# A change to a kernel

A Trainium2 kernel in raw Bass. Each change is traced through the code before it is run; then its result is given, and at the end why.

## The inputs

The reference program's inputs, by name, type and shape:

~~~text
x: float32 [3125, 256]
src: int32 [100000]
dst: int32 [100000]
edge_attr_64: float32 [100000, 64]
edge_type_16: int32 [100000]
edge_weight1: float32 [100000, 1]
L0_gnn_W1: float32 [320, 256]
L0_gnn_b1: float32 [256]
L0_gnn_W2: float32 [256, 256]
L0_gnn_b2: float32 [256]
L0_gnn_Wg: float32 [320, 256]
L0_gnn_bg: float32 [256]
L0_gnn_gamma: float32 [256]
L0_gnn_beta: float32 [256]
L0_mix_W_qk: float32 [2, 256, 256]
L0_mix_b_qk: float32 [2, 256]
L0_mix_W_v: float32 [256, 256]
L0_mix_b_v: float32 [256]
L0_mix_gamma: float32 [256]
L0_mix_beta: float32 [256]
L0_ffn_router_w: float32 [8, 256]
L0_ffn_w1: float32 [8, 256, 256]
L0_ffn_b1: float32 [8, 256]
L0_ffn_w2: float32 [8, 256, 256]
L0_ffn_b2: float32 [8, 256]
L1_gnn_weight: float32 [16, 256, 256]
L1_mix_Wq: float32 [256, 256]
L1_mix_Wkv: float32 [512, 256]
L1_mix_Wproj: float32 [256, 256]
L1_mix_bproj: float32 [256]
L1_ffn_W_gat: float32 [256, 16]
L1_ffn_att_src: float32 [4, 4]
L1_ffn_att_dst: float32 [4, 4]
L1_ffn_b_gat: float32 [16]
L1_ffn_ln_gamma: float32 [16]
L1_ffn_ln_beta: float32 [16]
L1_ffn_W1: float32 [4, 256, 512]
L1_ffn_b1: float32 [4, 512]
L1_ffn_W2: float32 [4, 512, 256]
L1_ffn_b2: float32 [4, 256]
L1_ffn_edge_index: int32 [2, 65536]
~~~

## The kernel

This version passes the check below. Parts that the changes do not touch are left out, as marked.

~~~python
import concourse.bass as bass
from concourse import mybir
from contextlib import ExitStack
F32, F32R, I32 = mybir.dt.float32, mybir.dt.float32r, mybir.dt.int32
ALU, ACT = mybir.AluOpType, mybir.ActivationFunctionType
AX = mybir.AxisListType
NODES, D, EDGES, DE = 3125, 256, 100000, 64
TP = 125
NT = NODES // TP
GROUP = 5
KB = D // 128
HALVES = ((0, 313), (313, 312))
GC = GROUP * TP
ET = 128
SUP = 4
ES = ET * SUP
NSUP = -(-EDGES // ES)
NET = NSUP * SUP
RELS, HEADS, HD = 16, 8, 32
WIN = 64
FAR_WIN = 512
# ... lines 22 to 24 left out
E0, E1 = 8, 4
F1 = 2 * D
GE, GSUP = 65536, 65536 // (128 * 4)
GH = 4
# ... lines 29 to 31 left out
class Chain:
    def __init__(self, eng, sem, base=0):
        self.eng, self.sem, self.base, self.n = eng, sem, base, 0
    def __call__(self, ins):
        self.n += 1
        ins.then_inc(self.sem, 1)
        self.eng.wait_ge(self.sem, self.base + self.n)
def bc(ap, dim, n):
    a = ap.unsqueeze(dim)
    shape = list(a.shape)
    shape[dim] = n
    return a.broadcast_to(shape)
# ... lines 44 to 46 left out
class Core:
    def __init__(self, nc, ctx, ins, out):
        self.nc, self.ctx, self.i, self.out = nc, ctx, ins, out
        self.live = []
        self.X = self.sb("X", [TP, NT, D])
        self.C = self.sb("C", [TP, NT, D])
        self.CT = self.sb("CT", [128, KB, NODES])
        self.big = self.sb("big", [128, 21504])
        self.ident = self.sb("ident", [128, 128])
        self.same_head = self.sb("same_head", [128, 128])
        self.mix = self.sb("mix", [128, KB, D])
# ... lines 58 to 63 stand in the diff
        self.kv = self.big[0:TP, 0:NT * 514].rearrange("p (t n) -> p t n", t=NT)
        self.sq = self.big[0:TP, 0:NT * D].rearrange("p (t n) -> p t n", t=NT)
        self.wt = self.big[:, 12864:12864 + 8192].rearrange("p (b n) -> p b n", b=KB)
        self.ready = nc.alloc_semaphore("constants_ready")
        self.psum = ctx.enter_context(nc.psum_tensor("psum", [128, 8, 512], F32))
        self.ps = [self.psum[:, i, :] for i in range(8)]
        self.table0 = nc.dram_tensor("table0", (NODES, 2 * D), F32, kind="Internal").ap()
        self.table1 = nc.dram_tensor("table1", (NODES * RELS, D), F32, kind="Internal").ap()
# ... lines 72 to 77 stand in the diff
        self.live.append(self.nc.alloc_semaphore(name))
        return self.live[-1]
# ... lines 80 to 83 left out
    def fence(self, eng):
        eng.wait_ge(self.ready, 1)
def stage_constants(c):
    nc = c.nc
    made, x_in = c.sem("const_steps"), c.sem("x_loaded")
    with nc.Block() as block:
# ... lines 90 to 95 left out
        def _(pool):
            step = Chain(pool, made)
            step(pool.memset(c.ident[:, :], 0.0))
            step(pool.affine_select(out=c.ident[:, :], in_=c.ident[:, :], compare_op=ALU.not_equal, fill=1.0,
                                    base=0, pattern=[[-1, 128]], channel_multiplier=1))
# ... lines 101 to 106 stand in the diff
                step(pool.memset(c.same_head[h * HD:(h + 1) * HD, h * HD:(h + 1) * HD], 1.0))
            pool.sem_inc(c.ready, 1)
# ... lines 109 to 120 left out
        do(do.eng.scalar_tensor_tensor(out=self.var, in0=self.gap, scalar=D / 4.0, in1=self.var, op0=ALU.mult, op1=ALU.add))
# ... lines 122 to 124 left out
        return do.eng.scalar_tensor_tensor(out=self.shift, in0=self.mean, scalar=-1.0, in1=self.rstd, op0=ALU.mult,
                                           op1=ALU.mult)
def stage_norm(c, tag, groups, keep):
    nc = c.nc
    ctx = ExitStack()
    with ctx:
# ... lines 131 to 137 left out
        rows = c.sb(tag + "rows", [TP, 2, max(width // 2, 1)], ctx=ctx)
        loads = [(g["w"], g["w_in"]) for g in groups] + [(g["bias"], g["bias_in"]) for g in groups if g["bias"] is not None]
# ... lines 140 to 146 left out
        w_in, dve_step = c.sem(tag + "w_in"), c.sem(tag + "dve_step")
        var_ready, std_ready, c_ready = c.sem(tag + "var"), c.sem(tag + "std"), c.sem(tag + "c_ready")
        staged, kept = c.sem(tag + "staged"), c.sem(tag + "kept")
        turned, unturned = c.sem(tag + "turned"), c.sem(tag + "unturned")
# ... lines 151 to 154 left out
        begun = c.sem(tag + "begun_storing")
# ... lines 156 to 169 left out
        def evac(eng, k, u, mine):
            t = k * GROUP + u
            col = 0
            for i, g in enumerate(groups):
                n = g["n"]
                if who[i][0] == mine:
# ... lines 176 to 190 left out
                    elif g["bias"] is not None:
                        ins = eng.tensor_tensor(dst, src, g["bias"], ALU.add)
# ... lines 193 to 296 left out
class Attention:
# ... lines 298 to 303 left out
        def sb(name, shape):
            return c.sb(tag + name, shape, ctx=ctx)
# ... lines 306 to 308 left out
        self.inv, self.at = sb("inv", [128, KB, N]), sb("at", [128, KB, N])
        self.loaded, self.q_in, self.low_ready, self.exp_ready, self.q_ready = (
            c.sem(tag + n) for n in ("loaded", "q_in", "low", "exp", "q_ready"))
        self.ctx_ready, self.at_ready, self.out_ready, self.halfway, self.added, self.part = (
            c.sem(tag + n) for n in ("ctx", "at", "out", "halfway", "added", "part"))
# ... lines 314 to 319 left out
        c, (h0, n), i = self.c, HALVES[h], g * 2 + h
# ... lines 321 to 347 left out
    def on_vector(self, dve, step, g, h, before):
        c, (h0, n), i = self.c, HALVES[h], g * 2 + h
        col = g * GC + h0
        low, q, inv, at = (a[:, :, 0:n] for a in (self.low, self.q, self.inv, self.at))
# ... lines 352 to 361 left out
        elif step in ("invert0", "invert1"):
# ... lines 363 to 368 left out
        else:
            dve.wait_ge(self.out_ready, i + 1)
            before()
            for b in range(KB):
                cols = c.agg[:, b, bass.ds(col, n)]
                c.fence(dve)
                ins = dve.scalar_tensor_tensor(out=cols, in0=c.ps[b][:, 0:n], scalar=self.bp[:, b:b + 1], in1=cols,
# ... lines 376 to 388 left out
        def sb(name, shape, dt=F32):
            return c.sb(tag + name, shape, dt, ctx=ctx)
        base_i, base_f = sb("base_i", [128, NSUP], I32), sb("base_f", [128, NSUP])
        src_i, rel = sb("src_i", [128, NET], I32), sb("rel", [128, NET])
        dst_i, neg = sb("dst_i", [128, NET], I32), sb("neg", [128, NET])
        far, far_i, most = sb("far", [1, 1]), sb("far_i", [1, 1], I32), sb("most", [128, 1])
        idx = sb("idx", [128, 2, SUP], I32)
        G = c.big[:, KB * AGGW:KB * AGGW + 2 * SUP * W].rearrange("p (j q w) -> p j q w", j=2, q=SUP)
        near_hot = sb("near_hot", [128, 2, WIN])
# ... lines 398 to 403 left out
        loads = [(base_i[:, :], c.i["dst_base"]), (src_i[:, :], c.i["src_t"]), (dst_i[:, :], c.i["dst_t"])]
# ... lines 405 to 415 left out
        loaded, prep, maxed, turned, flag, zeroed, first_done, cut = (
            c.sem(tag + n) for n in ("loaded", "prep", "maxed", "max_turned", "flag", "zeroed", "first_done", "cut"))
# ... lines 418 to 494 left out
            def step(k, u):
                for ahead, part in ((1, turn), (-2, total), (0, core), (3, edge_part)):
                    a = at(k, u + ahead)
                    if a:
                        part(a)
            loop(step)(pe)
        def act_pass(act, s, p):
            def step(k, u):
                a = at(k, u + 1)
                if not a:
                    return
                k, u, i, sp_, j, q = a
                act.wait_ge(s["z_turned"], p * NET + i + 3)
                act.wait_ge(s["core_ready"], p * NET + i + 1)
                act.activation(hT_hi[:, u % 2, :, :].rearrange("p b n -> p (b n)"),
                               c.ps[2 + u % 2][:, 0:KB * 128], ACT.Relu).then_inc(s["h_rounded"], 1)
                act.wait_ge(s["zs_ready"], p * NET + i + 2 * SUP + 1)
                act.wait_ge(s["msg_ready"], p * NET + i + 1)
                act.activation(gate[:, u % 2, :], Z[:, u % 2, D:2 * D], ACT.Sigmoid).then_inc(s["gate_ready"], 1)
                if q == SUP - 1 and not (isinstance(k, int) and sp_ + 2 >= NSUP):
                    rounded(sp_ + 2, j, k + 1)
# ... lines 516 to 523 left out
            def indices(sup, j):
                c.fence(dve)
                dve.tensor_copy(idx[:, j, :], src_i[:, bass.ds(sup * SUP, SUP)]).then_inc(s["idx_ready"], 1)
# ... lines 527 to 574 left out
            def step(k, u):
                for ahead, part in ((-1, message), (2, whole_row), (-1, hot), (1, hidden_lo)):
                    a = at(k, u + ahead)
                    if a:
                        part(a)
                a = at(k, u)
                if a and a[5] == SUP - 1 and not (isinstance(a[0], int) and a[3] + 2 >= NSUP):
                    attr_lo(a[3] + 2, a[4])
                a = at(k, u - 3)
                if a and a[5] == SUP - 1:
                    add_window(a)
# ... lines 586 to 613 left out
                    dve.sem_inc(s["h_ready"], 2)
# ... lines 615 to 678 left out
        def sb(name, shape, dt=F32):
            return c.sb(tag + name, shape, dt, ctx=ctx)
        base_i, base_f = sb("base_i", [128, NSUP], I32), sb("base_f", [128, NSUP])
        src_i, rel = sb("src_i", [128, NET], I32), sb("rel", [128, NET])
        dst_i, neg = sb("dst_i", [128, NET], I32), sb("neg", [128, NET])
        type_i, norm = sb("type_i", [128, NET], I32), sb("norm", [128, NET])
        far, far_i, most = sb("far", [1, 1]), sb("far_i", [1, 1], I32), sb("most", [128, 1])
        idx = sb("idx", [128, RING, SUP], I32)
# ... lines 687 to 690 left out
        near_hot = sb("near_hot", [128, HOTS, SUP, WIN])
# ... lines 692 to 695 left out
        loads = [(base_i[:, :], c.i["dst_base"]), (src_i[:, :], c.i["src_t"]), (dst_i[:, :], c.i["dst_t"]),
                 (type_i[:, :], c.i["type_t"]), (norm[:, :], c.i["norm_t"])]
        attention = Attention(c, tag + "t_", ctx)
        loaded, prep, maxed, turned, flag, zeroed, first_done = (
            c.sem(tag + n) for n in ("loaded", "prep", "maxed", "max_turned", "flag", "zeroed", "first_done"))
# ... lines 701 to 762 left out
            def step(k, v, beside=None):
                a = at(k, v)
                if a:
                    total(a, beside)
# ... lines 767 to 771 left out
            def indices(sup, j):
                c.fence(dve)
                dve.tensor_copy(idx[:, j, :], src_i[:, bass.ds(sup * SUP, SUP)]).then_inc(s["idx_ready"], 1)
# ... lines 775 to 784 left out
                dve.tensor_tensor(made, made, bc(norm[:, at_sup], 2, width), ALU.mult).then_inc(s["hot_ready"], 1)
# ... lines 786 to 797 left out
            def step(k, v, beside=None):
                a = at(k, v + 1)
                if a:
                    hots(a)
                if beside:
                    for q in range(SUP // 2):
                        beside(q)
                a = at(k, v - 1)
                if a:
                    add_window(a)
                if beside:
                    for q in range(SUP // 2, SUP):
                        beside(q)
# ... lines 811 to 886 left out
        def sb(name, shape, dt=F32):
            return c.sb(tag + name, shape, dt, ctx=ctx)
# ... lines 889 to 897 left out
        top_ready, turned, diag_ready, spread = (c.sem(tag + n) for n in ("top", "turned", "diag", "spread"))
# ... lines 899 to 1022 left out
        folded, staged, turned, unturned, step_ready, var_ready, std_ready, loaded = (
            c.sem(tag + n) for n in ("folded", "staged", "turned", "unturned", "step", "var", "std", "loaded"))
# ... lines 1025 to 1103 left out
        self.hot = [c.sb(tag + f"hot{i}", [TP, NT, n], ctx=ctx) for i in range(2)]
# ... lines 1105 to 1148 left out
def stage_experts(c, tag, n_exp, F, out):
    nc = c.nc
    ctx = ExitStack()
    FB = F // 128
    NG = NT // GROUP
    UNITS = 2 * NG
    H = len(HALVES) * FB
    with ctx:
        def sb(name, shape, dt=F32):
            return c.sb(tag + name, shape, dt, ctx=ctx)
        w1, w2 = sb("w1", [128, 2, KB, F]), sb("w2", [128, 2, FB, D])
        b1, b2 = sb("b1", [128, 2, FB]), sb("b2", [TP, 2, D])
        tmp = sb("tmp", [TP, 2, D])
        hid = c.big[:, 0:2 * FB * GC].rearrange("p (j f n) -> p j f n", j=2, f=FB)
        w_in = [c.sem(tag + f"w_in{j}") for j in range(2)]
        h_psum, h_ready, y_psum, y_half, y_added = (c.sem(tag + n) for n in ("h_psum", "h_ready", "y_psum", "y_half", "y_added"))
        n_body = n_exp // 2
        with nc.Block() as block:
# ... lines 1167 to 1224 left out
            def _(act):
                act.sem_inc(h_ready, 4)
                with act.Fori(0, n_body) as b:
                    for v in range(UNITS):
# ... lines 1229 to 1231 left out
                        for h0, cols in HALVES:
                            for f in range(FB):
                                act.wait_ge(h_psum, (b * UNITS + v) * H + n + 1)
                                act.activation(hid[:, v % 2, f, h0:h0 + cols], c.ps[n % 4][:, 0:cols], ACT.Gelu,
                                               bias=b1[:, j, f:f + 1]).then_inc(h_ready, 1)
# ... lines 1237 to 1268 left out
def stage_router_and_experts(c, tag, F):
    nc = c.nc
    ctx = ExitStack()
    CH = GH + GH * E1
    BODY = 2 * SUP
    NB = GSUP // 2
    ROW_SLOTS = 4
# ... lines 1276 to 1278 left out
    with ctx:
        def sb(name, shape, dt=F32):
            return c.sb(tag + name, shape, dt, ctx=ctx)
        def heads(ap):
            return ap.rearrange("p t (h e) -> p t h e", h=GH)
        rows_s, rows_d = sb("rows_s", [TP, NT, CH]), sb("rows_d", [TP, NT, 2 * GH])
        att = sb("att", [TP, 5, GH * E1])
        t16, agg = sb("t16", [TP, NT, 16]), sb("agg", [TP, NT, 16])
        ends, ends_t, ends_d, ends_all = sb("ends", [TP, 2 * GH]), sb("ends_t", [2 * GH, 1]), sb("ends_d", [2 * GH, 2 * GH]), sb("ends_all", [TP, 2 * GH])
        low, high, mid = sb("low", [TP, NT, GH]), sb("high", [TP, NT, GH]), sb("mid", [TP, NT, GH])
# ... lines 1289 to 1299 stand in the diff
        H = len(HALVES) * FB
        SLOTS = (0, 1, 0, 1, 2)
        STEPS = 6
# ... lines 1303 to 1313 stand in the diff
        def leaky(do, dve, out, x):
            do(dve.scalar_tensor_tensor(out=out, in0=x, scalar=0.2, in1=x, op0=ALU.mult, op1=ALU.max))
        with nc.Block() as block:
            @block.sync
            def _(sp):
                for dst, src in loads:
                    sp.dma_start(dst, src).then_inc(loaded, 16)
                sp.wait_ge(tables, 1)
# ... lines 1322 to 1328 stand in the diff
                do = Chain(dve, steps)
                for n, out in ((0, a_src), (1, a_dst)):
# ... lines 1331 to 1347 left out
                do(dve.tensor_tensor(ends[:, 0:GH], ends_all[:, 0:GH], ends_all[:, GH:2 * GH], ALU.add))
                do(dve.tensor_reduce(far[:, 0:1], ends[0:1, 0:GH], AX.X, ALU.max))
# ... lines 1350 to 1362 stand in the diff
            def _(pe):
                pe.wait_ge(ends_ready, 1)
                pe.transpose(c.ps[0][0:2 * GH, 0:TP], ends[:, :], c.ident[0:TP, 0:TP]).then_inc(turned, 1)
# ... lines 1366 to 1372 stand in the diff
                        n = p * GSUP + k * ROW_SLOTS + j
                        pool.wait_ge(s["idx_ready"], n + 1)
                        pool.wait_ge(s["R_ready"], n + 1)
                        pool.sem_inc(s["begun"], 1)
                        for q in range(SUP):
                            pool.indirect_dma_start(S[:, j, q, :], None, c.gsrc,
                                                    bass.IndirectOffsetOnAxis(idx[:, j, 0, q:q + 1], 0)).then_inc(
# ... lines 1380 to 1383 left out
            def dve_pass(dve, p, turn, g):
                def indices(k, j):
                    c.fence(dve)
                    dve.tensor_copy(idx[:, j, 0, :], src_i[:, bass.ds((k * ROW_SLOTS + j) * SUP, SUP)]).then_inc(s["idx_half"], 1)
                    c.fence(dve)
                    dve.tensor_copy(idx[:, j, 1, :], dst_i[:, bass.ds((k * ROW_SLOTS + j) * SUP, SUP)]).then_inc(s["idx_ready"], 1)
# ... lines 1390 to 1408 stand in the diff
                    dve.wait_ge(s["spread_ready"], n * SUP + 1)
                    dve.tensor_copy(R[:, j % 2, :, 0:GH], w[:, j % 2, :, :]).then_inc(s["R_half"], 1)
                    dve.tensor_tensor(R[:, j % 2, :, GH:CH].rearrange("p q (h e) -> p q h e", h=GH),
                                      S[:, j, :, GH:CH].rearrange("p q (h e) -> p q h e", h=GH),
                                      bc(w[:, j % 2, :, :], 3, E1), ALU.mult).then_inc(s["R_ready"], 1)
                def hots(k, j):
                    for q in range(SUP):
                        i = p * GSUP * SUP + (k * ROW_SLOTS + j) * SUP + q
                        at = (k * ROW_SLOTS + j) * SUP + q
                        dve.wait_ge(s["tile_used"], i + 1)
                        if q == 0:
# ... lines 1420 to 1429 stand in the diff
                    weighted(k, j)
                    if not last:
                        indices(k + 1, j)
                    if not (last and j == ROW_SLOTS - 1):
                        logits(*((k, j + 1) if j + 1 < ROW_SLOTS else (k + 1, 0)))
                    hots(k, j)
# ... lines 1436 to 1443 left out
            def pe_pass(pe, p):
                def body(k, first, last):
                    for u in range(BODY):
# ... lines 1447 to 1465 stand in the diff
            with eng.If(more > 0):
                work(eng)
        with nc.Block() as block:
# ... lines 1469 to 1483 left out
                            pool.sem_inc(s["begun"], 1)
# ... lines 1485 to 1489 left out
                    pe.sem_inc(s["tile_used"], 2)
# ... lines 1491 to 1495 left out
            def _(dve):
                def work(dve):
# ... lines 1498 to 1505 left out
                    dve.sem_inc(s["R_ready"], ROW_SLOTS)
                    dve.sem_inc(s["spread_ready"], 1)
# ... lines 1508 to 1513 left out
                        dve.wait_ge(s["tile_used"], (p + 1) * GSUP * SUP + 2)
# ... lines 1515 to 1532 left out
                    do = Chain(dve, step, ROUNDS * PER + first.n)
# ... lines 1534 to 1542 stand in the diff
        w1_in, w2_in, zeroed, h_psum, h_ready, y_psum, y_kept, Y_in = (
            c.sem(tag + n) for n in ("w1_in", "w2_in", "zeroed", "h_psum", "h_ready", "y_psum", "y_kept", "Y_in"))
# ... lines 1545 to 1573 left out
        def sp_experts(sp):
            load_w1(sp, 0)
            load_w2(sp, 0)
            def expert(e, more):
                for g in range(NG):
# ... lines 1579 to 1586 left out
                    for a, b in ROWS:
                        c.fence(sp)
                        sp.dma_start(c.experts[bass.ds(e, 1), g * GC:(g + 1) * GC].rearrange("a (t p) d -> p (a t) d", p=TP)[a:b],
                                     y[a:b, SLOTS[g], :, :]).then_inc(y_stored[SLOTS[g]], 16)
            with sp.Fori(0, E1 - 1) as e:
                expert(e, True)
            expert(E1 - 1, False)
            for j in range(3):
                sp.wait_ge(y_stored[j], 32 * (E1 * USES[j] + 1))
            for e in range(E1):
                for a, b in ROWS:
                    sp.dma_start(Y[e][a:b, :, :], c.experts[e].rearrange("(t p) d -> p t d", p=TP)[a:b]).then_inc(Y_in, 16)
        def pe_experts(pe):
            def hidden(e, g, n):
                f, h = h_list[n]
# ... lines 1602 to 1610 stand in the diff
                if q == 0:
# ... lines 1612 to 1619 stand in the diff
                                     stop=(f == FB - 1))
                last.then_inc(y_psum, 1)
            def do_step(n, e, g, step):
                work = []
                if e is not None:
                    ahead, q = pieces(step)
                    if after(e, g):
# ... lines 1627 to 1645 stand in the diff
                f, h = h_list[n]
                h0, cols = HALVES[h]
                if g == 0 and n == 0:
                    act.wait_ge(w1_in, (e + 1) * 32)
# ... lines 1650 to 1668 stand in the diff
                        for m in made:
# ... lines 1670 to 1679 stand in the diff
            def _(sp):
                def work(sp):
                    sp.dma_start(gdst_v, rows_d[:, :, :]).then_inc(guarded, 16)
                    sp.wait_ge(guarded, 16)
                if_far(sp, work)
                sp.sem_inc(tables, 1)
                sp_experts(sp)
# ... lines 1687 to 1696 stand in the diff
            def _(act):
                act.sem_inc(h_ready, 4)
                act.sem_inc(y_kept, 2)
# ... lines 1700 to 1702 left out
                act.activation(own[:, :, :], own[:, :, :], ACT.Exp).then_inc(own_ready, 1)
# ... lines 1704 to 1707 left out
                act.activation(router.best[1][:, :], router.best[1][:, :], ACT.Exp).then_inc(e_ready, 1)
            @block.vector
# ... lines 1710 to 1723 stand in the diff
                do(dve.tensor_tensor(heads(t16[:, :, :]), heads(h), bc(own[:, :, :], 3, E1), ALU.mult))
                do(dve.tensor_tensor(t16[:, :, :], t16[:, :, :], acc[:, :, GH:CH], ALU.add))
# ... lines 1726 to 1780 left out
def build(nc, ins, out, stop=99):
    ctx = ExitStack()
    with ctx:
# ... lines 1784 to 1806 left out
        with ExitStack() as sub:
            kvw = c.sb("kv_w1", [128, KB, 512], ctx=sub)
            no_bias = dict(bias=None, bias_in=None)
            stage_norm(c, "n2_", [dict(w=c.wt[:, :, n * 512:(n + 1) * 512],
                                       w_in=blocks(ins["rel_w"])[:, :, n * 512:(n + 1) * 512], n=512, out=None, **no_bias)
# ... lines 1812 to 1822 left out
def prepare(i):
# ... lines 1824 to 1826 left out
    def cols(v):
# ... lines 1828 to 1833 left out
    dst = edges(i["dst"], -4000)
# ... lines 1835 to 1858 left out
    for tag, name, n in (("m0_", "L0_ffn_", E0), ("m1_", "L1_ffn_", E1)):
# ... lines 1860 to 1862 left out
        a[tag + "b2"] = np.ascontiguousarray(np.broadcast_to(i[name + "b2"][:, None, :], (n, TP, D)))
    a["gat_vectors"] = np.ascontiguousarray(np.broadcast_to(np.stack([i["L1_ffn_" + n].reshape(-1) for n in (
# ... lines 1865 to 1870 stand in the diff
    import concourse.bacc as bacc
    from concourse.bass_utils import run_bass_kernel_spmd as run
    nc = bacc.Bacc("TRN2", target_bir_lowering=False, num_devices=1)
    arrays = prepare({k: np.asarray(v) for k, v in inputs.items()})
    ins = {n: nc.dram_tensor(f"in_{n}", a.shape, mybir.dt.from_np(a.dtype), kind="ExternalInput").ap()
# ... lines 1876 to 1880 left out
~~~

## The check

Each version is built for the chip and then run in the instruction-level simulator with its race detector on. The run must end, and the outputs must be finite and agree with the reference within bounds. A version can fail by a data race, a semaphore race, a deadlock, NaN or inf, wrong values, a read of memory that it has not written, or a refusal by the build. The simulator fills memory that was never written with NaN and refuses most reads of bytes that still belong to an earlier tile.

## Change 1, to the kernel above

~~~diff
--- before.py
+++ after.py
@@ -58,6 +58,7 @@
         self.mix_c = self.sb("mix_c", [128, D])
         self.ones = self.sb("ones", [128, 128])
         self.iota = self.sb("iota", [128, 128])
+        self.row = self.sb("row", [128, 1])
         self.gate = self.sb("gate", [TP, NT, 16])
         self.eps = self.sb("eps", [128, 1])
         self.agg = self.big[:, 0:KB * AGGW].rearrange("p (b n) -> p b n", b=KB)
@@ -72,6 +73,7 @@
         self.gsrc = nc.dram_tensor("gsrc", (NODES, 20), F32, kind="Internal").ap()
         self.experts = nc.dram_tensor("experts", (E1, NODES, D), F32, kind="Internal").ap()
         self.gdst = nc.dram_tensor("gdst", (NODES, 8), F32, kind="Internal").ap()
+        self.gpart = nc.dram_tensor("gpart", (GSUP, SUP * 128), F32, kind="Internal").ap()
     def sb(self, name, shape, dt=F32, ctx=None):
         return (ctx or self.ctx).enter_context(self.nc.sbuf_tensor(name, shape, dt))
     def sem(self, name):
@@ -101,6 +103,8 @@
             step(pool.memset(c.ones[:, :], 1.0))
             step(pool.memset(c.eps[:, :], EPS))
             step(pool.iota(c.iota[:, :], pattern=[[1, 128]], base=0, channel_multiplier=0,
+                           allow_small_or_imprecise_dtypes=True))
+            step(pool.iota(c.row[:, :], pattern=[[0, 1]], base=0, channel_multiplier=1,
                            allow_small_or_imprecise_dtypes=True))
             step(pool.memset(c.same_head[:, :], 0.0))
             for h in range(128 // HD):
@@ -1289,11 +1293,12 @@
         x4, y4, own = sb("x4", [TP, NT, GH]), sb("y4", [TP, NT, GH]), sb("own", [TP, NT, GH])
         far, far_i = sb("far", [1, 2]), sb("far_i", [1, 1], I32)
         src_i, dst_i = sb("src_i", [128, GSUP * SUP], I32), sb("dst_i", [128, GSUP * SUP], I32)
-        lo, hi = sb("lo", [128, GSUP * SUP]), sb("hi", [128, GSUP * SUP])
         idx = sb("idx", [128, ROW_SLOTS, 2, SUP], I32)
         S, T = sb("S", [128, ROW_SLOTS, SUP, CH]), sb("T", [128, ROW_SLOTS, SUP, 2 * GH])
         w, R = sb("w", [128, 2, SUP, GH]), sb("R", [128, 2, SUP, CH])
-        row_hot, spread = sb("row_hot", [128, 2, TP]), sb("spread", [128, 2, NT, CH])
+        picked = sb("picked", [128, 2, SUP, 2 * GH])
+        turned_hot = sb("turned_hot", [128, 2, SUP * 128], F32R)
+        d_hi, d_lo = sb("d_hi", [TP, NT * 2 * GH], F32R), sb("d_lo", [TP, NT * 2 * GH], F32R)
         router = Router(c, tag, E1, ctx)
         st = sb("st", [TP, 4, NT])
         FB, NG = F // 128, NT // GROUP
@@ -1303,11 +1308,28 @@
         w1, w2, b1, b2 = sb("w1", [128, KB, F]), sb("w2", [128, FB, D]), sb("b1", [128, FB]), sb("b2", [1, D])
         hid = c.big[:, 0:3 * FB * GC].rearrange("p (j f n) -> p j f n", j=3, f=FB)
         y = c.big[0:TP, 3 * FB * GC:][:, 0:3 * GROUP * D].rearrange("p (j q d) -> p j q d", j=3, q=GROUP)
+        rest = c.big[:, 3 * FB * GC + 3 * GROUP * D:]
+        cuts = [0]
+        def part(n):
+            cuts.append(cuts[-1] + n)
+            return rest[:, cuts[-2]:cuts[-1]]
+        lo, hi = part(GSUP * SUP), part(GSUP * SUP)
+        both_lo, both_hi = (rest[:, n * GSUP * SUP:][:, 0:8 * GSUP * SUP].rearrange("p (b n) -> p b n", b=2)[:, :, 0:GSUP * SUP]
+                            for n in range(2))
+        dst_rows_i = rest[:, 6 * GSUP * SUP:][:, 0:GSUP * SUP].bitcast(I32)
+        spread = part(2 * SUP * NT * CH).rearrange("p (j q t c) -> p j q t c", j=2, q=SUP, t=NT)
+        row_hot = part(2 * SUP * TP).rearrange("p (j q n) -> p j q n", j=2, q=SUP)
+        off_row = part(2 * SUP * TP).rearrange("p (j q n) -> p j q n", j=2, q=SUP)
+        at_block = part(ROW_SLOTS * SUP * NT).rearrange("p (j q t) -> p j q t", j=ROW_SLOTS, q=SUP)
+        part_in = part(2 * SUP * 128).rearrange("p (j n) -> p j n", j=2)
+        chosen_rows = part(SUP * NT * 2 * GH).rearrange("p (q t c) -> p q t c", q=SUP, t=NT)
         Y = [c.big[0:TP, e * NT * D:(e + 1) * NT * D].rearrange("p (t d) -> p t d", t=NT) for e in range(E1 - 1)] + [c.C]
         zeros = sb("zeros", [1, NT * CH])
         h = c.gate[:, :, 0:16]
         a_src, a_dst, m_dst = rows_s[:, :, 0:GH], rows_d[:, :, 0:GH], rows_d[:, :, GH:2 * GH]
-        loads = [(att[:, :, :], c.i["gat_vectors"]), (src_i[:, :], c.i["gat_src"]), (dst_i[:, :], c.i["gat_dst"])]
+        loads = [(att[:, :, :], c.i["gat_vectors"]), (src_i[:, :], c.i["gat_src"]), (dst_i[:, :], c.i["gat_dst"]),
+                 (dst_rows_i, c.i["gat_dst_rows"])]
+        split_up, parts_in = c.sem(tag + "split_up"), c.sem(tag + "parts_in")
         loaded, steps, ends_ready, turned, diag_ready, all_ready, flag, tables, tables_in = (
             c.sem(tag + n) for n in ("loaded", "steps", "ends", "turned", "diag", "all", "flag", "tables", "tables_in"))
         gsrc_v, gdst_v = (a.rearrange("(t p) d -> p t d", p=TP) for a in (c.gsrc, c.gdst))
@@ -1322,7 +1344,10 @@
                 for a, b in ROWS:
                     sp.dma_start(gsrc_v[a:b], rows_s[a:b, :, :]).then_inc(tables_in, 16)
                     sp.dma_start(gdst_v[a:b], rows_d[a:b, :, :]).then_inc(tables_in, 16)
+                sp.wait_ge(split_up, 1)
+                sp.dma_start(c.gpart, both_hi[:, 1, :]).then_inc(parts_in, 16)
                 sp.wait_ge(tables_in, 64)
+                sp.wait_ge(parts_in, 16)
             @block.vector
             def _(dve):
                 dve.wait_ge(loaded, 16 * len(loads))
@@ -1350,13 +1375,15 @@
                 do(dve.tensor_scalar(far[:, 1:2], far[:, 0:1], SPAN, None, ALU.is_gt))
                 do(dve.tensor_copy(far_i[:, :], far[:, 1:2]))
                 dve.sem_inc(tables, 1)
-                do(dve.tensor_copy(hi[:, :], dst_i[:, :]))
-                do(dve.memset(lo[:, :], 0.0))
+                do(dve.tensor_copy(hi, dst_i[:, :]))
+                do(dve.tensor_copy(both_hi[:, 1, :], dst_rows_i))
+                do(dve.memset(both_lo, 0.0))
                 for k in range(1, NT + 1):
-                    do(dve.scalar_tensor_tensor(out=lo[:, :], in0=hi[:, :], scalar=float(k * TP), in1=lo[:, :],
+                    do(dve.scalar_tensor_tensor(out=both_lo, in0=both_hi, scalar=float(k * TP), in1=both_lo,
                                                 op0=ALU.is_ge, op1=ALU.add))
-                do(dve.scalar_tensor_tensor(out=hi[:, :], in0=lo[:, :], scalar=-float(TP), in1=hi[:, :], op0=ALU.mult,
+                do(dve.scalar_tensor_tensor(out=both_hi, in0=both_lo, scalar=-float(TP), in1=both_hi, op0=ALU.mult,
                                             op1=ALU.add))
+                dve.sem_inc(split_up, 1)
                 do(dve.tensor_scalar(src_i[:, :], src_i[:, :], float(NODES - 1), None, ALU.min))
                 do(dve.tensor_scalar(dst_i[:, :], dst_i[:, :], float(NODES - 1), None, ALU.min))
             @block.tensor
@@ -1366,7 +1393,8 @@
                 pe.wait_ge(diag_ready, 1)
                 pe.matmul(c.ps[1][0:TP, 0:2 * GH], c.ones[0:2 * GH, 0:TP], ends_d[:, :], start=True,
                           stop=True).then_inc(all_ready, 1)
-        def sums(mode, s):
+        near_hot, near_spread = row_hot[:, :, 0, :], spread[:, :, 0, :, :]
+        def counts(s):
             def pool_pass(pool, p, turn, g):
                 with pool.Fori(0, GSUP // ROW_SLOTS) as k:
                     for j in range(ROW_SLOTS):
@@ -1390,19 +1418,9 @@
                 def logits(k, j):
                     n = p * GSUP + k * ROW_SLOTS + j
                     dve.wait_ge(g[j], (turn * (GSUP // ROW_SLOTS) + k + 1) * 16 * 2 * SUP)
-                    src, dst, m = S[:, j, :, 0:GH], T[:, j, :, 0:GH], T[:, j, :, GH:2 * GH]
                     dve.wait_ge(s["R_ready"], n + ROW_SLOTS - 1)
-                    if mode == "above":
-                        dve.tensor_tensor(w[:, j % 2, :, :], src, m, ALU.is_gt).then_inc(s["w_ready"], 1)
-                        return
-                    dve.tensor_tensor(w[:, j % 2, :, :], src, dst, ALU.add).then_inc(s["e_steps"], 1)
-                    dve.wait_ge(s["e_steps"], n * 3 + 1)
-                    dve.scalar_tensor_tensor(out=w[:, j % 2, :, :], in0=w[:, j % 2, :, :], scalar=0.2, in1=w[:, j % 2, :, :],
-                                             op0=ALU.mult, op1=ALU.max).then_inc(s["e_steps"], 1)
-                    dve.wait_ge(s["e_steps"], n * 3 + 2)
-                    dve.tensor_tensor(w[:, j % 2, :, :], w[:, j % 2, :, :], m, ALU.subtract).then_inc(s["e_steps"], 1)
-                    dve.wait_ge(s["e_steps"], n * 3 + 3)
-                    dve.tensor_scalar(w[:, j % 2, :, :], w[:, j % 2, :, :], 0.0, None, ALU.min).then_inc(s["e_ready"], 1)
+                    dve.tensor_tensor(w[:, j % 2, :, :], S[:, j, :, 0:GH], T[:, j, :, GH:2 * GH],
+                                      ALU.is_gt).then_inc(s["w_ready"], 1)
                 def weighted(k, j):
                     n = p * GSUP + k * ROW_SLOTS + j
                     dve.wait_ge(s["w_ready"], n + 1)
@@ -1420,10 +1438,10 @@
                             dve.wait_ge(s["R_half"], p * GSUP + k * ROW_SLOTS + j + 1)
                             dve.wait_ge(s["R_ready"], p * GSUP + k * ROW_SLOTS + j + 1 + ROW_SLOTS)
                         c.fence(dve)
-                        dve.tensor_scalar(row_hot[:, q % 2, :], c.iota[:, 0:TP], hi[:, bass.ds(at, 1)], None,
+                        dve.tensor_scalar(near_hot[:, q % 2, :], c.iota[:, 0:TP], hi[:, bass.ds(at, 1)], None,
                                           ALU.is_equal).then_inc(s["hot_ready"], 1)
                         c.fence(dve)
-                        dve.scalar_tensor_tensor(out=spread[:, q % 2, :, :], in0=bc(c.iota[:, 0:NT], 2, CH),
+                        dve.scalar_tensor_tensor(out=near_spread[:, q % 2, :, :], in0=bc(c.iota[:, 0:NT], 2, CH),
                                                  scalar=lo[:, bass.ds(at, 1)], in1=bc(R[:, j % 2, q, :], 1, NT),
                                                  op0=ALU.is_equal, op1=ALU.mult).then_inc(s["spread_ready"], 1)
                 def supertile(k, j, last=False):
@@ -1447,19 +1465,19 @@
                         i = p * GSUP * SUP + k * BODY + u
                         pe.wait_ge(s["hot_ready"], i + 1)
                         pe.wait_ge(s["spread_ready"], i + 2)
-                        pe.matmul(c.ps[7][0:TP, 0:NT * CH], row_hot[:, u % 2, :],
-                                  spread[:, u % 2, :, :].rearrange("p t c -> p (t c)"),
+                        pe.matmul(c.ps[7][0:TP, 0:NT * CH], near_hot[:, u % 2, :],
+                                  near_spread[:, u % 2, :, :].rearrange("p t c -> p (t c)"),
                                   start=first and u == 0, stop=last and u == BODY - 1).then_inc(s["tile_used"], 1)
                 body(0, True, False)
                 with pe.Fori(1, NB - 1) as k:
                     body(k, False, False)
                 body(NB - 1, False, True)
             return pool_pass, dve_pass, pe_pass
-        names = ("idx_half", "idx_ready", "begun", "R_half", "R_ready", "e_steps", "e_ready", "w_ready",
+        names = ("idx_half", "idx_ready", "begun", "R_half", "R_ready", "w_ready",
                  "spread_ready", "hot_ready", "tile_used", "moved", "stored")
         acc = c.ps[7][0:TP, 0:NT * CH].rearrange("p (t c) -> p t c", t=NT)
         s = {n: c.sem(tag + "g_" + n) for n in names}
-        pool_pass, dve_pass, pe_pass = sums("above", s)
+        pool_pass, dve_pass, pe_pass = counts(s)
         gathered = [[c.sem(f"{tag}g_in{n}_{j}") for j in range(ROW_SLOTS)] for n in range(SETS)]
         def if_far(eng, work):
             more = eng.value_load(far_i[0:1, 0:1], min_val=0, max_val=1)
@@ -1534,9 +1552,92 @@
                     do(dve.tensor_copy(m_dst, own[:, :, :]))
                 half_steps = c.sem(tag + "g_half")
                 if_far(dve, work)
+        names = ("idx_ready", "begun", "cut", "part_in0", "part_in1", "turned_ready", "block_ready", "looked_up",
+                 "picked", "e_steps", "e_ready", "w_ready", "R_ready", "spread_ready", "off_ready", "hot_ready", "used")
         s = {n: c.sem(tag + "w_" + n) for n in names}
         w_in = [c.sem(f"{tag}w_in{j}") for j in range(ROW_SLOTS)]
-        wpool, wdve, _ = sums("weights", s)
+        found = c.psum[:, 3:5, :].rearrange("p b (h n) -> p (b h) n", h=2)
+        def gather_sources(pool):
+            with pool.Fori(0, GSUP // ROW_SLOTS) as k:
+                for j in range(ROW_SLOTS):
+                    pool.wait_ge(s["idx_ready"], k * ROW_SLOTS + j + 1)
+                    pool.sem_inc(s["begun"], 1)
+                    for q in range(SUP):
+                        pool.indirect_dma_start(S[:, j, q, :], None, c.gsrc,
+                                                bass.IndirectOffsetOnAxis(idx[:, j, 0, q:q + 1], 0)).then_inc(w_in[j], 16)
+        def weigh_edges(dve):
+            STEPS_E = 5
+            def indices(k, j):
+                c.fence(dve)
+                dve.tensor_copy(idx[:, j, 0, :], src_i[:, bass.ds((k * ROW_SLOTS + j) * SUP, SUP)]).then_inc(s["idx_ready"], 1)
+            def turned(k, j):
+                n = k * ROW_SLOTS + j
+                dve.wait_ge(s[f"part_in{j % 2}"], 16 * (k * (ROW_SLOTS // 2) + j // 2 + 1))
+                dve.wait_ge(s["looked_up"], n + 1)
+                dve.tensor_scalar(turned_hot[0:TP, j % 2, :], part_in[0:TP, j % 2, :], c.row[0:TP, :], None,
+                                  ALU.is_equal).then_inc(s["turned_ready"], 1)
+                c.fence(dve)
+                dve.tensor_tensor(at_block[:, j, :, :], bc(c.iota[:, 0:NT], 1, SUP),
+                                  bc(lo[:, bass.ds(n * SUP, SUP)], 2, NT), ALU.is_equal).then_inc(s["block_ready"], 1)
+            def pick(k, j):
+                n = k * ROW_SLOTS + j
+                dve.wait_ge(s["looked_up"], n + 1 + 2)
+                dve.wait_ge(s["block_ready"], n + 1)
+                dve.tensor_tensor(chosen_rows, found[:, :, 0:NT * 2 * GH].rearrange("p q (t c) -> p q t c", c=2 * GH),
+                                  bc(at_block[:, j, :, :], 3, 2 * GH), ALU.mult).then_inc(s["picked"], 1)
+                dve.wait_ge(s["picked"], n + 1)
+                dve.tensor_reduce(picked[:, j % 2, :, :], chosen_rows.rearrange("p q t c -> p q c t"), AX.X,
+                                  ALU.add).then_inc(s["e_steps"], 1)
+                x, d, m = w[:, j % 2, :, :], picked[:, j % 2, :, 0:GH], picked[:, j % 2, :, GH:2 * GH]
+                dve.wait_ge(s["e_steps"], n * STEPS_E + 1)
+                dve.wait_ge(w_in[j], (k + 1) * 16 * SUP)
+                dve.tensor_tensor(x, S[:, j, :, 0:GH], d, ALU.add).then_inc(s["e_steps"], 1)
+                dve.wait_ge(s["e_steps"], n * STEPS_E + 2)
+                dve.scalar_tensor_tensor(out=x, in0=x, scalar=0.2, in1=x, op0=ALU.mult, op1=ALU.max).then_inc(s["e_steps"], 1)
+                dve.wait_ge(s["e_steps"], n * STEPS_E + 3)
+                dve.tensor_tensor(x, x, m, ALU.subtract).then_inc(s["e_steps"], 1)
+                dve.wait_ge(s["e_steps"], n * STEPS_E + 4)
+                dve.tensor_scalar(x, x, 0.0, None, ALU.min).then_inc(s["e_steps"], 1)
+                dve.wait_ge(s["e_steps"], n * STEPS_E + 5)
+                dve.sem_inc(s["e_ready"], 1)
+            def weighted(k, j):
+                n = k * ROW_SLOTS + j
+                dve.wait_ge(s["w_ready"], n + 1)
+                dve.tensor_tensor(R[:, j % 2, :, GH:CH].rearrange("p q (h e) -> p q h e", h=GH),
+                                  S[:, j, :, GH:CH].rearrange("p q (h e) -> p q h e", h=GH),
+                                  bc(R[:, j % 2, :, 0:GH], 3, E1), ALU.mult).then_inc(s["R_ready"], 1)
+            def scattered(k, j):
+                n = k * ROW_SLOTS + j
+                dve.wait_ge(s["used"], n + 1)
+                dve.wait_ge(s["R_ready"], n + 1)
+                dve.tensor_tensor(spread[:, j % 2, :, :, :], bc(at_block[:, j, :, :], 3, CH), bc(R[:, j % 2, :, :], 2, NT),
+                                  ALU.mult).then_inc(s["spread_ready"], 1)
+            def supertile(k, j, last=False):
+                def ahead(n):
+                    return (k, j + n) if j + n < ROW_SLOTS else None if last else (k + 1, j + n - ROW_SLOTS)
+                weighted(k, j)
+                if not last:
+                    dve.wait_ge(s["R_ready"], k * ROW_SLOTS + j + 1)
+                    indices(k + 1, j)
+                if ahead(1):
+                    pick(*ahead(1))
+                if ahead(2):
+                    turned(*ahead(2))
+                scattered(k, j)
+            flat = rows_d[:, :, :].rearrange("p t c -> p (t c)")
+            cut = Chain(dve, s["cut"])
+            cut(dve.tensor_copy(d_hi[:, :], flat))
+            cut(dve.tensor_tensor(d_lo[:, :], flat, d_hi[:, :].bitcast(F32), ALU.subtract))
+            for j in range(ROW_SLOTS):
+                indices(0, j)
+            turned(0, 0)
+            turned(0, 1)
+            pick(0, 0)
+            with dve.Fori(0, GSUP // ROW_SLOTS - 1) as k:
+                for j in range(ROW_SLOTS):
+                    supertile(k, j)
+            for j in range(ROW_SLOTS):
+                supertile(GSUP // ROW_SLOTS - 1, j, last=True)
         own_in, own_ready, var_ready, std_ready, e_in, e_ready, chosen, guarded = (
             c.sem(tag + n) for n in ("own_in", "own_ready", "var", "std", "e_in", "e_out", "chosen", "guarded"))
         done2 = c.sem(tag + "steps2")
@@ -1602,9 +1703,9 @@
                 h0, cols = HALVES[h]
                 if g == 0 and n == 0:
                     pe.wait_ge(w1_in, (e + 1) * 32)
-                pe.wait_ge(h_ready, (e * NG + g) * H + n + 1)
+                pe.wait_ge(h_ready, (e * NG + g) * H + n + (4 if g == 0 and n == 0 else 2))
                 for kb in range(KB):
-                    last = pe.matmul(c.ps[n % 4][:, 0:cols], w1[:, kb, f * 128:(f + 1) * 128],
+                    last = pe.matmul(c.ps[(g * H + n) % 3][:, 0:cols], w1[:, kb, f * 128:(f + 1) * 128],
                                      c.CT[:, kb, g * GC + h0:g * GC + h0 + cols], start=(kb == 0), stop=(kb == KB - 1))
                 last.then_inc(h_psum, 1)
             def output(e, g, q):
@@ -1612,8 +1713,8 @@
                     if g == 0:
                         pe.wait_ge(w2_in, (e + 1) * 32)
                     pe.wait_ge(h_ready, (e * NG + g + 1) * H + 4)
-                pe.wait_ge(y_kept, (e * NG + g) * GROUP + q + 1)
-                bank = c.ps[4 + q % 3][0:TP, 0:D]
+                pe.wait_ge(y_kept, (e * NG + g) * GROUP + q + (2 if g == 0 and q == 0 else 1))
+                bank = c.ps[5 + (g * GROUP + q) % 2][0:TP, 0:D]
                 pe.matmul(bank, c.ones[0:1, 0:TP], b2[0:1, :], start=True, stop=False)
                 for f in range(FB):
                     last = pe.matmul(bank, hid[:, SLOTS[g], f, q * TP:(q + 1) * TP], w2[:, f, :], start=False,
@@ -1627,19 +1728,35 @@
                         work += [(hidden, *after(e, g), m) for m in ahead]
                     if q is not None:
                         work += [(output, e, g, q)]
+                if not (isinstance(n, int) and n + 2 >= GSUP):
+                    look_up(n + 2, (n if step is None else step) % 2)
+                j = (n if step is None else step) % 2
+                pe.wait_ge(s["hot_ready"], n + 1)
+                pe.wait_ge(s["spread_ready"], n + 1)
                 for u in range(SUP):
-                    i = n * SUP + u
-                    pe.wait_ge(s["hot_ready"], i + 1)
-                    pe.wait_ge(s["spread_ready"], i + 2)
-                    pe.matmul(c.ps[7][0:TP, 0:NT * CH], row_hot[:, u % 2, :],
-                              spread[:, u % 2, :, :].rearrange("p t c -> p (t c)"), start=False,
-                              stop=isinstance(n, int) and i == GSUP * SUP - 1).then_inc(s["tile_used"], 1)
+                    last = pe.matmul(c.ps[7][0:TP, 0:NT * CH], row_hot[:, j, u, :],
+                                     spread[:, j, u, :, :].rearrange("p t c -> p (t c)"), start=False,
+                                     stop=isinstance(n, int) and n == GSUP - 1 and u == SUP - 1)
+                    if u == SUP - 1:
+                        last.then_inc(s["used"], 1)
                     if u < len(work):
                         work[u][0](*work[u][1:])
+            def look_up(n, j):
+                pe.wait_ge(s["turned_ready"], n + 1)
+                if not (isinstance(n, int) and n == 0):
+                    pe.wait_ge(s["picked"], n)
+                for q in range(SUP):
+                    out = found[:, q, 0:NT * 2 * GH]
+                    hot = turned_hot[0:TP, j, q * 128:(q + 1) * 128]
+                    pe.matmul(out, hot, d_hi[:, :], start=True, stop=False)
+                    last = pe.matmul(out, hot, d_lo[:, :], start=False, stop=True)
+                last.then_inc(s["looked_up"], 1)
             pe.wait_ge(zeroed, 1)
             pe.matmul(c.ps[7][0:TP, 0:NT * CH], c.ones[0:1, 0:TP], zeros[0:1, :], start=True, stop=False)
+            look_up(0, 0)
             for n in range(H):
                 hidden(0, 0, n)
+            look_up(1, 1)
             program(pe, do_step)
         def act_experts(act):
             def gelu(e, g, n):
@@ -1650,19 +1767,40 @@
                 if n == 0:
                     act.wait_ge(y_psum, (e * NG + g) * GROUP + 1)
                 act.wait_ge(h_psum, (e * NG + g) * H + n + 1)
-                act.activation(hid[:, SLOTS[g], f, h0:h0 + cols], c.ps[n % 4][:, 0:cols], ACT.Gelu,
+                act.activation(hid[:, SLOTS[g], f, h0:h0 + cols], c.ps[(g * H + n) % 3][:, 0:cols], ACT.Gelu,
                                bias=b1[:, f:f + 1]).then_inc(h_ready, 1)
             def keep(e, g, q):
                 if q == 0:
                     j = SLOTS[g]
                     act.wait_ge(y_stored[j], 32 * (e * USES[j] + SLOTS[:g].count(j) + 1))
                 act.wait_ge(y_psum, (e * NG + g) * GROUP + q + 1 + 2 * GROUP)
-                act.activation(y[:, SLOTS[g], q, :], c.ps[4 + q % 3][0:TP, 0:D], ACT.Copy).then_inc(y_kept, 1)
+                act.activation(y[:, SLOTS[g], q, :], c.ps[5 + (g * GROUP + q) % 2][0:TP, 0:D], ACT.Copy).then_inc(y_kept, 1)
+            def weights(n, j):
+                act.wait_ge(s["e_ready"], n + 1)
+                act.wait_ge(s["spread_ready"], n - 1) if not (isinstance(n, int) and n < 2) else None
+                act.activation(R[:, j, :, 0:GH], w[:, j, :, :], ACT.Exp).then_inc(s["w_ready"], 1)
+            def rows(n, j):
+                act.wait_ge(s["used"], n + 1)
+                for q in range(SUP):
+                    c.fence(act)
+                    act.activation(off_row[:, j, q, :], c.iota[:, 0:TP], ACT.Square, scale=-1.0,
+                                   bias=hi[:, bass.ds(n * SUP + q, 1)]).then_inc(s["off_ready"], 1)
+                act.wait_ge(s["off_ready"], n * SUP + SUP)
+                act.activation(row_hot[:, j, :, :], off_row[:, j, :, :], ACT.Relu, scale=-1.0,
+                               bias=c.ones[:, 0:1]).then_inc(s["hot_ready"], 1)
+            def load_part(n, j):
+                if not (isinstance(n, int) and n < 2):
+                    act.wait_ge(s["turned_ready"], n - 1)
+                c.fence(act)
+                act.dma_start(part_in[:, j, :], c.gpart[bass.ds(n, 1), :].broadcast_to([128, SUP * 128])).then_inc(
+                    s[f"part_in{j}"], 16)
             def do_step(n, e, g, step):
+                j = (n if step is None else step) % 2
                 if not (isinstance(n, int) and n == GSUP - 1):
-                    j = 1 - (n if step is None else step) % 2
-                    act.wait_ge(s["e_ready"], n + 2)
-                    act.activation(w[:, j, :, :], w[:, j, :, :], ACT.Exp).then_inc(s["w_ready"], 1)
+                    weights(n + 1, 1 - j)
+                    rows(n + 1, 1 - j)
+                if not (isinstance(n, int) and n + 4 >= GSUP):
+                    load_part(n + 4, j)
                 if e is not None and step > 0:
                     made, q = pieces(step - 1)
                     if after(e, g):
@@ -1670,10 +1808,14 @@
                             gelu(*after(e, g), m)
                     if q is not None:
                         keep(e, g, q)
+            load_part(0, 0)
+            load_part(1, 1)
+            rows(0, 0)
+            load_part(2, 0)
+            load_part(3, 1)
             for n in range(H):
                 gelu(0, 0, n)
-            act.wait_ge(s["e_ready"], 1)
-            act.activation(w[:, 0, :, :], w[:, 0, :, :], ACT.Exp).then_inc(s["w_ready"], 1)
+            weights(0, 0)
             program(act, do_step)
         with nc.Block() as block:
             @block.sync
@@ -1687,10 +1829,11 @@
             @block.gpsimd
             def _(pool):
                 pool.wait_ge(tables, 2)
-                wpool(pool, 0, 0, w_in)
+                gather_sources(pool)
             @block.tensor
             def _(pe):
-                pe.sem_inc(s["tile_used"], 2)
+                pe.sem_inc(s["used"], 2)
+                pe.sem_inc(s["looked_up"], 2)
                 pe.sem_inc(y_psum, 2 * GROUP)
                 pe_experts(pe)
             @block.scalar
@@ -1710,14 +1853,12 @@
             def _(dve):
                 do = Chain(dve, done2)
                 dve.memset(zeros[:, :], 0.0).then_inc(zeroed, 1)
-                dve.sem_inc(s["R_ready"], ROW_SLOTS)
-                dve.sem_inc(s["spread_ready"], 1)
                 do(dve.tensor_tensor(x4[:, :, :], a_src, a_dst, ALU.add))
                 leaky(do, dve, y4[:, :, :], x4[:, :, :])
                 dve.tensor_tensor(own[:, :, :], y4[:, :, :], m_dst, ALU.subtract).then_inc(own_in, 1)
-                wdve(dve, 0, 0, w_in)
+                weigh_edges(dve)
                 dve.wait_ge(own_ready, 1)
-                dve.wait_ge(s["tile_used"], GSUP * SUP + 2)
+                dve.wait_ge(s["used"], GSUP + 2)
                 do(dve.tensor_tensor(x4[:, :, :], acc[:, :, 0:GH], own[:, :, :], ALU.add))
                 do(dve.tensor_scalar(x4[:, :, :], x4[:, :, :], 1e-16, None, ALU.add))
                 do(dve.reciprocal(y4[:, :, :], x4[:, :, :]))
@@ -1865,6 +2006,7 @@
         "att_src", "att_dst", "b_gat", "ln_gamma", "ln_beta")]), (TP, 5, 16)))
     for n, row in (("gat_src", 0), ("gat_dst", 1)):
         a[n] = np.ascontiguousarray(i["L1_ffn_edge_index"][row].reshape(-1, ET).T)
+    a["gat_dst_rows"] = np.ascontiguousarray(i["L1_ffn_edge_index"][1].reshape(GSUP, -1))
     return a
 def kernel(**inputs):
     import numpy as np
~~~

### Trace

1. Hunks in order.
- `row` [128,1], DRAM `gpart` (128, 512) and an iota for `row` are added.
- The separate `lo`, `hi`, `row_hot` and `spread` go. `picked`, `turned_hot`, `d_hi` and `d_lo` come.
- `rest` of `c.big` now carries `lo, hi, spread, row_hot, off_row, at_block, part_in, chosen_rows`.
- The first block splits `both_hi`/`both_lo` and stores `gpart` (`split_up`, `parts_in`).
- `sums` becomes `counts`.
- A new pass is added: `gather_sources`, `weigh_edges`, `look_up` into banks 3 and 4, `rows`, `load_part`.
- Hidden banks become `(g * H + n) % 3`. Output banks become `5 + (g * GROUP + q) % 2`.
- The final wait becomes `used >= GSUP + 2`. The input `gat_dst_rows` is added.

2. Layout of `rest`. FB=4, GC=625, so hid takes 7500 and y takes 3840; `rest` starts at column 11340 of 21504, leaving 10164. CH=4+16=20. In columns of big:
- lo 11340-11852
- hi 11852-12364
- spread (4000) to 16364
- row_hot to 17364
- off_row to 18364
- at_block (400) to 18764
- part_in to 19788
- chosen_rows (800) to 20588

It fits. Separate SBUF falls: 4096+1000+4000 bytes leave, while 256+4096+1600+4 come.

3. Does the first block's split collide? `both_lo` is rest 0-511 and 2048-2559. `both_hi` is 512-1023 and 2560-3071. `dst_rows_i` is 3072-3583. They are disjoint, and the first halves equal `lo` and `hi`. Each DVE op goes through `do`, then `dve.sem_inc(split_up, 1)`. The store of [128,512] into `gpart` is awaited by `sp.wait_ge(parts_in, 16)` before the block ends. The later `load_part` reads landed data.

4. Look-up ring. `look_up(n)` waits turned_ready n+1 and picked n, so pick(n-1) has finished reading banks 3 and 4. `turned(n+2)` waits looked_up n+3, which with the offset of 2 means look_up n is done, freeing `turned_hot[:, n % 2]`. Two q slots share a bank, and each starts with `start=True`. The Trainium skill's PSUM page says such a start clears bits, not data, over the bank, and each q group is complete before the next one starts. The values survive. `d_hi`/`d_lo` are written under `Chain` before `turned(0,0)`.

5. Does it deadlock? At supertile 0, DVE `weighted(0)` needs weights(0), which follows the first gelus; `hidden(0,0,n)` is issued by PE after look_up(0). pick(1) needs looked_up 4, i.e. look_up(1), issued before `program`. turned(2) needs look_up(0) and the load of part 2, which waits turned_ready 1. A middle trip n=60: PE's look_up(62) needs turned(62) and pick(61), both in DVE supertile 60. That one needs weights(60) (ACT step 59) and look_up(61) (PE step 59). ACT rows(61) needs used 62, i.e. supertile 59. scattered(60) needs used 61, i.e. supertile 58. The last, 127, issues nothing ahead. No cycle appears.

6. Expert banks. Hidden index N reuses a bank after 3, and h_ready has offset 4, so gelu N-3 being done means N+2, as written. At an expert boundary 39 % 3 = 0 meets bank 0 again: gelu N-1 needs N+4, as written. For outputs, reuse distance 2 with offset 2 gives M+1; at a boundary 24 % 2 = 0 meets 0, giving M+2, as written. These numbers match, and banks 3, 4 and 7 are untouched by the experts.

7. Other DVE/ACT reuse. ACT writes `R[:, j, :, 0:GH]` for n after spread_ready n-1, so scattered(n-2) has read it. `w` for n+1 is rewritten after w_ready n+1, later than exp(n-1). `S` is refilled only after `indices(k+1, j)`, which sits behind R_ready. `chosen_rows` is rewritten after the e_steps waits cover the reduce. `off_row` is overwritten after `used` n+2 for rows(n+1), which includes the Relu of n-1. All hold. `part_in` is reloaded after the turned_ready of its last reader.

8. Who else uses those columns of `c.big`? `Y = [c.big[0:TP, e * NT * D:(e + 1) * NT * D] ...]`, with NT*D=6400, for e=0,1,2: Y[0] 0-6400, Y[1] 6400-12800, Y[2] 12800-19200. Y[1] covers all of lo and hi and the start of spread. Y[2] covers the rest of spread, row_hot, off_row, at_block and part of part_in. Formerly only `hid` and `y` lay there, both finished once the experts were stored.

9. What holds the Y loads back? The printed lines run together: `sp.wait_ge(y_stored[j], 32 * (E1 * USES[j] + 1))`, then `sp.dma_start(Y[e][a:b, :, :], ...)`. There is no wait on `used`, `spread_ready`, `hot_ready` or `block_ready`. The diff does not alter them.

10. Does y_stored imply the edge pass is over? There are E1*NG*STEPS = 4*5*6 = 120 expert steps against GSUP=128 supertiles, so eight supertiles run with `e` None. `program` is left out, so their place is unseen. If they trail, DVE still reads `lo` for `turned` and writes `spread`, ACT reads `hi`, and PE reads both for 120-127 while Y lands.

If they lead, the last expert step is n=127. Output q=4 is issued no later than PE step 127, before or between its matmuls, and ACT's last `keep` waits only `y_psum`. PE's last matmul reads of `row_hot`/`spread` for 127 need not be complete before that keep, its store and the Y load; nothing waits for `used` on this path. With keeps lagging one step (`pieces(step - 1)`), that output sits at PE step 126, before even `scattered(127)` is ordered.

11. Could the DVE's final `dve.wait_ge(s["used"], GSUP + 2)` close this? It orders DVE's later reads of `acc`, not SP's DMA, which runs in the same block on its own queue. The skill's overview page states that engines run in parallel and synchronise only through semaphores. No semaphore leads from the edge pass to SP here, so the suspicion stands for either placement.

12. Weighing: shapes, space, rings and bank counts hold. The Y loads overwrite live `lo`, `hi`, `spread` and `row_hot` with nothing ordering them against DVE, ACT and PE accesses. Wrong values could follow from the overwrite, but the race detector should report the unordered accesses first. The forecast is a data race.

Verdict before the run: it fails with a data race (chance of passing: 6 in 100).

### Result

The version failed with a data race.

~~~text
RaceCondition: Single-core race (core 0)
WRITE(big) without proper synchronization with prior op READ(big) which is DVE instruction #7083, but this WRITE is only synchronized with DVE instructions through #7082. The current op is SDMA packets on HWDGE queue of SP (qSPDynamicHW) engines 0,1,2,3,4,5,6,7,8,9,10,11,12,13,14,15 (#679 on engine 0).
Prior Instruction I-21774 : DVE TensorTensor out=[dt.float32@big_set+18464:[[21504, 128], [1, 100]]] in=[dt.float32@iota_set:[[128, 128], [0, 4], [1, 25]], dt.float32@big_set:R[DVE_tmp_21779][[21504, 128], [1, 4], [0, 25]]] op=AluOpType.is_equal  update:S[g1_w_block_ready]++1
Current Instruction I-16765 :  SP DMACopy out=[dt.float32@big_set+6400:[[21504, 112], [256, 25], [1, 256]]] in=[dt.float32@experts_set+800000:[[256, 112], [32000, 25], [1, 256]]] queue=qSPDynamicHW mode=Copy oob_is_err=True cce_op=AluOpType.bypass single_packet=False ant_dge_precooked=True  update:S[g1_Y_in]+=16
~~~

## Trying a fix

Steps 8 to 10 found it: I-16765 loads `Y[1]` at 6400-12800 over `lo` (11340-11852), still read by I-21774, the `at_block` comparison with `block_ready`. SP must wait for `used` at `GSUP + 2`, whose last matmul follows every reader and writer on DVE, ACT and PE.

~~~diff
--- before.py
+++ after.py
@@ -1695,4 +1695,5 @@
             for j in range(3):
                 sp.wait_ge(y_stored[j], 32 * (E1 * USES[j] + 1))
+            sp.wait_ge(s["used"], GSUP + 2)
             for e in range(E1):
                 for a, b in ROWS:
~~~

The count is 2 + 128 = 130. The last matmul waits for `hot_ready` 128 and `spread_ready` 128, so ACT is past `rows(127)` and DVE past `scattered(127)`; the `part_in` loads were awaited by `turned`. No printed step of the edge pass needs `Y_in`, so no cycle appears. The remaining risk is a second fault in the last supertiles or wrong values, which the abort may have hidden. Chance of passing: 85 in 100.

The patched version passed the check.

The run confirms the wait in the simulator; the patched version was not run on a chip. It cures the fault but adds more order than needed: `Y[0]` ends at column 6399 and `Y[3]` is `c.C`, so neither overlaps the buffers in `rest`, yet both now wait for `used`. That gives up their possible overlap with the last supertiles. The change's other parts stay.

## Why change 1 failed

The deciding rule, from the Trainium skill's overview page, is that engines synchronise only through semaphores, so a load into shared columns needs one that covers their last access on each engine. A chip would be exposed too: experts' rows could replace `lo`, `hi` or `spread` while in use (not run). In the original kernel `lo`, `hi`, `row_hot` and `spread` were separate tensors, so the same Y loads touched none of them.

The trace in hindsight. Steps 8 to 10 decided it: the column ranges, the missing wait and the 120 against 128.

Four statements are false as worded. Step 10, "PE reads both": of the buffers that sentence names, `lo`, `spread` and `hi`, PE reads only `spread`; its other operand is `row_hot`. Step 10, "nothing waits for `used` on this path": ACT runs `rows` before `keep`; in the placement discussed, `rows(127)` waits for 128, covering supertiles through 125, not 127. Step 11, "No semaphore leads from the edge pass to SP here": the message shows ordering through DVE #7082, one instruction short of the read it names. Step 12 repeats this with "nothing ordering them": earlier accesses are ordered, the last ones are not.

Step 10 left the place of the eight spare supertiles open because `program` is left out. The message fits them coming last: `load_part(123)` waits for `turned_ready` 122, which covers the `tensor_scalar` of `turned(121)` but not its `at_block` write, and 121 % 4 = 1 is the slot named. That placement remains likely, not shown; the wait in the patched version covers either one.

To carry over. When separate buffers move into a shared arena, list every later writer of those columns and check that its waits cover the last read and the last write of them on each engine, and every DMA that reads or writes them, not only the arena's former users.
